# A change to a kernel

A Trainium2 kernel in Tile for eight cores. Each change is traced through the code before it is run; then its result is given, and at the end why.

## The inputs

From the reference program:

~~~python
kernel_name = 'mk_adaln_d1_jaxref_r8_8e0eb6'
~~~

The reference program's inputs, by name, type and shape, before any split over the cores:

~~~text
L0_attn_x: bfloat16 [8, 512, 128]
L0_attn_Wq: bfloat16 [128, 128]
L0_attn_bq: bfloat16 [128]
L0_attn_Wk: bfloat16 [128, 128]
L0_attn_bk: bfloat16 [128]
L0_attn_Wv: bfloat16 [128, 128]
L0_attn_bv: bfloat16 [128]
L0_attn_Wo: bfloat16 [128, 128]
L0_attn_bo: bfloat16 [128]
L0_attn_Wpk: bfloat16 [128, 128]
L0_attn_bpk: bfloat16 [128]
L0_attn_Wpq: bfloat16 [128, 128]
L0_attn_bpq: bfloat16 [128]
L0_attn_rel_emb: bfloat16 [128, 128]
L0_ffn_gate_w: bfloat16 [8, 128]
L0_ffn_expert_gate: bfloat16 [8, 352, 128]
L0_ffn_expert_up: bfloat16 [8, 352, 128]
L0_ffn_expert_down: bfloat16 [8, 128, 352]
L0_ffn_shared_gate: bfloat16 [352, 128]
L0_ffn_shared_up: bfloat16 [352, 128]
L0_ffn_shared_down: bfloat16 [128, 352]
L0_c: bfloat16 [8, 128]
L0_wmod: bfloat16 [128, 768]
~~~

## The kernel

This version passes the check below.

~~~python
import math
import numpy as np
import ml_dtypes
import concourse.bass as bass
import concourse.tile as tile
from concourse import mybir
from concourse.kernels.custom_comms.mesh import tile_mesh_allgather_device
BF = mybir.dt.bfloat16
F32 = mybir.dt.float32
AF = mybir.ActivationFunctionType
ALU = mybir.AluOpType
S = 1.0 / math.sqrt(24.0)
EPS = 1e-5
CORES = ("core_a", "core_b", "hbm")
G8 = [list(range(8))]
def input_shard_spec():
    return {"L0_attn_x": (CORES, None, None), "L0_c": (CORES, None)}
def _consts():
    p = np.arange(128)
    c = np.zeros((128, NC16), np.float32)
    c[:, 0:128] = np.eye(128)
    for w_ in range(2):
        z = c[:, 128 + 256 * w_:384 + 256 * w_].reshape(128, 16, 16)
        z[p, p // 8, p % 8] = 1.0
    c[:, 640:656] = (p[:, None] // 8 == np.arange(16)[None, :])
    f = c[:, 656:]
    f[:, 0:16] = (15 - p[:, None] // 8 == np.arange(16)[None, :])
    for j in range(2):
        for v in range(3):
            rows = p % 16 < 8
            if v < 2:
                rows = rows | (p % 16 == 8 + 2 * v) | (p % 16 == 9 + 2 * v)
            f[:, 16 + 3 * j + v] = ((p // 16) % 2 == j) & rows
    f[:, 22] = ((p % 16 == 8) | (p % 16 == 10))
    f[:, 23] = ((p % 16 == 9) | (p % 16 == 11))
    f[:, 24] = -0.5
    f[:, 25] = np.where(p < 32, 1.0, 0.0)
    f[:, 26] = np.where(p < 32, 0.0, 1.0)
    f[:, 32:40] = np.arange(8)[None, :]
    for r in range(128):
        f[32 * (r // 32) + 8, 40 + r] = 1.0
    return c.astype(ml_dtypes.bfloat16)
NC16 = 656 + 168
FAR = [(0, 192, 448, 0, 0), (2, 448, 512, 0, 0), (1, 320, 512, 0, 0), (2, 0, 192, 64, 1), (1, 0, 64, 192, 1), (3, 64, 320, 0, 1)]
BAND = [(0, 448, 512, 0, 0), (2, 192, 448, 0, 2), (0, 0, 192, 64, 2), (3, 320, 512, 0, 2), (1, 64, 320, 0, 2), (3, 0, 64, 192, 1)]
E = 384
def kernel(tc, ins, outs):
    nc = tc.nc
    out = outs[0]
    V, A, PE, GP, SP = nc.vector, nc.scalar, nc.tensor, nc.gpsimd, nc.sync
    c16d = nc.inline_tensor(_consts(), name="c16d")
    with tc.sbuf_pool(name="sb", bufs=1) as sb, tc.sbuf_pool(name="wk", bufs=3) as wk, \
            tc.psum_pool(name="pss", bufs=3) as pss, tc.psum_pool(name="psw", bufs=2) as psw, \
            tc.tile_pool(name="dr", bufs=1, space=bass.MemoryType.DRAM) as drp, tc.manual_schedule():
        def S2():
            return pss.tile([128, 2, 512], F32, tag="s", name="s")
        def W(dt=F32):
            return psw.tile([128, 512], dt, tag="w", name="w")
        def bias(i, n, eng):
            eng.dma_start(out=brow[:, i, :], in_=ins["L0_attn_" + n].rearrange("(o d) -> o d", o=1))
        nat = {n: sb.tile([128, 128], BF, name="nat" + n) for n in ("Wpk", "Wpq", "rel_emb", "Wq", "Wk", "Wv", "Wo")}
        def ldw(n, eng):
            eng.dma_start(out=nat[n][:], in_=ins["L0_attn_" + n][:, :])
        xt = sb.tile([128, 4, 128], BF, name="xt")
        brow = sb.tile([1, 6, 128], BF, name="brow")
        c16 = sb.tile([128, NC16], BF, name="c16")
        ccol = sb.tile([128, 1], BF, name="ccol")
        wmod = sb.tile([128, 768], BF, name="wmod")
        gwn = sb.tile([8, 128], BF, name="gwn")
        SP.dma_start(out=xt[:], in_=ins["L0_attn_x"][0].rearrange("(p t) d -> p t d", t=4))
        A.dma_start(out=c16[:], in_=c16d[:, :])
        ldw("rel_emb", SP)
        A.dma_start(out=ccol[:], in_=ins["L0_c"][:, :].rearrange("o k -> k o"))
        ldw("Wpk", SP)
        A.dma_start(out=wmod[:], in_=ins["L0_wmod"][:, :])
        ldw("Wpq", SP)
        ldw("Wq", SP)
        ldw("Wk", SP)
        ldw("Wv", SP)
        ldw("Wo", SP)
        bias(4, "bv", SP)
        bias(5, "bo", SP)
        SP.dma_start(out=gwn[:], in_=ins["L0_ffn_gate_w"][:, :])
        bias(2, "bpk", GP)
        bias(3, "bpq", GP)
        bias(0, "bq", GP)
        bias(1, "bk", GP)
        ident = c16[:, 0:128]
        ones = sb.tile([1, 512], BF, name="ones")
        wrm = sb.tile([128, 512], BF, name="wrm")
        V.memset(wrm[:], 0.0)
        V.memset(ones[:], 1.0)
        def warm(n):
            pw = W()
            for i in range(n):
                PE.matmul(pw[:], wrm[:, 0:128], wrm[:], start=True, stop=True)
        warm(10)
        cf = sb.tile([128, 40], F32, name="cf")
        V.tensor_copy(cf[:], c16[:, 656:696])
        sm = cf[:, 0:16]
        V.tensor_scalar(cf[:, 25:26], cf[:, 25:26], S, cf[:, 26:27], op0=ALU.mult, op1=ALU.add)
        fmask = cf[:, 16:22]
        mva = sb.tile([128, 4, 2], F32, name="mva")
        mvb = sb.tile([128, 4, 2], F32, name="mvb")
        bst = sb.tile([128, 8, 6], F32, name="bst")
        rsa = sb.tile([128, 4], F32, name="rsa")
        rsb = sb.tile([128, 4], F32, name="rsb")
        def rstd(mv, rs):
            V.tensor_scalar(rs[:], mv[:, :, 1], EPS, None, op0=ALU.add)
            GP.tensor_tensor(rs[:], rs[:], cf[:, 24:25].to_broadcast([128, 4]), op=ALU.pow)
        for t in range(4):
            V.bn_stats(bst[:, t, :], xt[:, t, :])
        for t in range(4):
            V.bn_aggr(mva[:, t, :], bst[:, t, :])
        rstd(mva, rsa)
        th = sb.tile([128, 1], F32, name="th")
        sc = sb.tile([128, 1], F32, name="sc")
        scb = sb.tile([128, 128], BF, name="scb")
        A.activation(th[:], ccol[:], AF.Tanh, scale=0.5)
        V.tensor_scalar(th[:], th[:], 1.0, 0.5, op0=ALU.add, op1=ALU.mult)
        V.tensor_tensor(sc[:], th[:], ccol[:], op=ALU.mult)
        V.tensor_copy(scb[:], sc[:, 0:1].to_broadcast([128, 128]))
        def tr(srcs):
            ps = W(BF)
            for i, s_ in enumerate(srcs):
                PE.transpose(ps[:, i * 128:(i + 1) * 128], s_, ident)
            return ps
        p1 = tr([nat["rel_emb"][:], nat["Wpk"][:], nat["Wpq"][:]])
        wpT = sb.tile([128, 3, 128], BF, name="wpT")
        A.copy(wpT[:], p1[:, 0:384].rearrange("p (a c) -> p a c", a=3))
        relT = wpT[:, 0, :]
        relR = sb.tile([128, 128], BF, name="relR")
        V.tensor_copy(relR[:, 0:1], p1[:, 127:128])
        V.tensor_copy(relR[:, 1:128], p1[:, 0:128][:, 126::-1])
        pm = W()
        for i in range(4):
            PE.matmul(pm[:, i:i + 1], brow[:, i, :], ones[:, 0:1], start=True, stop=True)
        for j, blk in enumerate((0, 1, 3, 4)):
            PE.matmul(pm[:, 4 + j:5 + j], wmod[:, blk * 128:(blk + 1) * 128], scb[:, 0:1], start=True, stop=True)
        warm(1)
        bmf = sb.tile([128, 10], F32, name="bmf")
        bcol = sb.tile([128, 2], BF, name="bcol")
        V.tensor_copy(bmf[:, 0:8], pm[:, 0:8])
        mcol = bmf[:, 4:8]
        ends = sb.tile([128, 4], F32, name="ends")
        ext = sb.tile([128, 2, E], BF, name="ext")
        dre = drp.tile([2, 128 * E], BF, name="dre")
        RT = [sb.tile([128, 16, E], BF, name=f"RT{w_}") for w_ in range(2)]
        RK, RQ = RT
        pt = S2()
        for w_ in range(2):
            PE.matmul(pt[:, w_, 0:128], wpT[:, 1 + w_, :], relT if w_ == 0 else relR[:], start=True, stop=True)
        pgt = [S2(), S2()]
        for b in range(4):
            for w_ in range(2):
                PE.matmul(pgt[b // 2][32 * w_:32 * w_ + 32, b % 2, :], ones[:, 0:32], brow[:, w_, :].unsqueeze(1).to_broadcast([1, 4, 128]),
                          start=True, stop=False, skip_group_check=True)
        V.tensor_scalar(bmf[:, 8:9], bmf[:, 3:4], S, None, op0=ALU.mult)
        for w_ in range(2):
            ps = pt[:, w_, 0:128]
            mul = (1.0, S)[w_]
            bc = bmf[:, 2 + w_:3 + w_]
            V.tensor_scalar(ends[:, 2 * w_:2 * w_ + 2], ps[:, 0:128:127] if w_ == 0 else ps[:, 127::-127], bc, mul, op0=ALU.add, op1=ALU.mult)
            V.tensor_tensor(c16[:, 128 + 256 * w_:384 + 256 * w_].rearrange("p (h e) -> p h e", e=16)[:, :, 9 - w_:12 - w_:2],
                            c16[:, 640:656].unsqueeze(2).to_broadcast([128, 16, 2]),
                            ends[:, 2 * w_:2 * w_ + 2].unsqueeze(1).to_broadcast([128, 16, 2]), op=ALU.mult)
        V.tensor_copy(bcol[:], bmf[:, 0:2])
        V.tensor_scalar(bmf[:, 5:8:2], bmf[:, 5:8:2], 1.0, None, op0=ALU.add)
        Zq, Zk = c16[:, 128:384], c16[:, 384:640]
        pz = W()
        PE.matmul(pz[:, 0:256], nat["Wq"][:], Zq, start=True, stop=True)
        PE.matmul(pz[:, 256:512], nat["Wk"][:], Zk, start=True, stop=True)
        pad = sb.tile([128, 2, 16, 16], BF, name="pad")
        A.copy(pad[:], pz[:].rearrange("p (w h e) -> p w h e", w=2, h=16))
        pcol = W()
        for w_ in range(2):
            for X in range(2):
                PE.matmul(pcol[:, 2 * w_ + X:2 * w_ + X + 1], (Zq, Zk)[w_][:, X * 128:X * 128 + 128], bcol[:, w_:w_ + 1], start=True, stop=True)
        col = sb.tile([128, 4], F32, name="col")
        xn = sb.tile([128, 4, 128], BF, name="xn")
        for t in range(4):
            V.tensor_scalar(xn[:, t, :], xt[:, t, :], mva[:, t, 0:1], rsa[:, t:t + 1], op0=ALU.subtract, op1=ALU.mult)
        ph = tr([xn[:, t, :] for t in range(4)])
        hT = sb.tile([128, 512], BF, name="hT")
        V.tensor_scalar(hT[:].rearrange("c (p t) -> c t p", t=4), ph[:].rearrange("c (t p) -> c t p", t=4),
                        mcol[:, 1:2], mcol[:, 0:1], op0=ALU.mult, op1=ALU.add)
        V.tensor_scalar(col[:, 0:2], pcol[:, 0:2], S, cf[:, 22:23], op0=ALU.mult, op1=ALU.add)
        V.tensor_scalar(col[:, 2:4], pcol[:, 2:4], cf[:, 23:24], None, op0=ALU.add)
        for w_ in range(2):
            ps = pt[:, w_, 0:128]
            lo, hi = (0, 1) if w_ == 0 else (3, 2)
            A.activation(ext[:, w_, 0:128], ends[:, lo:lo + 1].to_broadcast([128, 128]), AF.Copy)
            A.activation(ext[:, w_, 256:384], ends[:, hi:hi + 1].to_broadcast([128, 128]), AF.Copy)
            A.activation(ext[:, w_, 128:256], ps, AF.Identity, scale=(1.0, S)[w_], bias=bmf[:, (2, 8)[w_]:(3, 9)[w_]])
            SP.dma_start(out=dre[w_].rearrange("(d h c) -> h d c", d=8, h=16), in_=ext[:, w_, :])
        gp_ = sb.tile([128, 16, 16, 8], BF, tag="gp", name="gp_")[0:64]
        for b in range(16):
            for w_ in range(2):
                PE.matmul(pgt[b // 8][32 * w_:32 * w_ + 32, b // 4 % 2, b % 4 * 128:b % 4 * 128 + 128], hT[:, b:512:16], pad[:, w_, :, 0:8],
                          start=False, stop=True, skip_group_check=True)
        for b4 in range(4):
            o_ = gp_[:, :, 12 - 4 * b4:16 - 4 * b4, :][:, :, ::-1, :]
            i_ = pgt[b4 // 2][0:64, b4 % 2, :].rearrange("a (b h d) -> a h b d", b=4, h=16)
            if b4 // 2:
                A.activation(o_, i_, AF.Copy, scale=cf[0:64, 25:26])
            else:
                V.tensor_scalar(o_, i_, cf[0:64, 25:26], None, op0=ALU.mult)
        def table_read(w_, X):
            src = dre[w_]
            n = 8 * E if X == 0 else 8 * E - 16
            SP.dma_start(out=RT[w_][:].rearrange("p h x -> p (h x)")[:, X * 8 * E:X * 8 * E + n],
                         in_=bass.AP(src.tensor, src.offset + (1 - w_) + X * 8 * E, [[1, 16], [16 * E, 8], [1, n]]))
        for X in range(2):
            for w_ in range(2):
                table_read(w_, X)
        qx = [sb.tile([128, 512], BF, name=f"q{X}") for X in range(2)]
        kx = [sb.tile([128, 512], BF, name=f"k{X}") for X in range(2)]
        kv = [sb.tile([128, 6, 512], BF, name=f"kv{X}") for X in range(2)]
        pqk = [None, None]
        def proj(X):
            pqk[X] = (W(), W())
            for w_ in range(2):
                PE.matmul(pqk[X][w_][:], pad[:, w_, X * 8:X * 8 + 8, :].rearrange("p h c -> p (h c)"), hT[:], start=True, stop=True)
        proj(0)
        A.activation(qx[0][:], pqk[0][0][:], AF.Identity, scale=S, bias=col[:, 0:1])
        V.tensor_scalar(kx[0][:], pqk[0][1][:], col[:, 2:3], None, op0=ALU.add)
        for jv in (0, 1, 3, 4):
            V.tensor_scalar(kv[0][:, jv, :], kx[0][:], fmask[:, jv:jv + 1], None, op0=ALU.mult)
        MK = sb.tile([128, 48, 256], BF, tag="MK", name="MK")
        vaug = sb.tile([128, 4, 16, 32], BF, name="vaug")
        for z in range(4):
            GP.memset(MK[:, 16 + 4 * z:20 + 4 * z, :].rearrange("p s x -> p (s x)").bitcast(F32), 0.0)
        GP.memset(vaug[:].bitcast(F32), 0.0)
        GP.memset(vaug[:, :, :, 8:9], 1.0)
        P = sb.tile([128, 16, 1024], BF, tag="P", name="P")
        pbt = {}
        def qk(ps, X, i, pieces, last):
            g, j = i // 2, i % 2
            for ip, (kt, q0, q1, col_, v) in enumerate(pieces):
                c0 = (kt % 2) * 256 + col_
                yield lambda ip=ip, kt=kt, q0=q0, q1=q1, c0=c0, v=v: PE.matmul(
                    ps[:, kt // 2, c0:c0 + q1 - q0], kv[X][32 * g:32 * g + 32, 3 * j + v, kt * 128:kt * 128 + 128],
                    qx[X][32 * g:32 * g + 32, q0:q1], start=(ip < 2), stop=last, skip_group_check=True)
        def zipped(*gens):
            for fs in zip(*gens):
                for f in fs:
                    f()
        def exp_far(ps, X, i):
            A.activation(P[:, X * 8 + i, :], ps[:].rearrange("p b x -> p (b x)"), AF.Exp)
        def pos(ps, X, i):
            h = X * 8 + i
            if (X, i // 4) not in pbt:
                pbt[X, i // 4] = wk.tile([128, 4, 1024], BF, tag="pb", name="pb", bufs=2)
            for B in range(2):
                for jj in range(16):
                    kts = [k for k in (2 * B, 2 * B + 1) if 0 <= 8 * k - 4 + jj < 32]
                    a0 = 8 * kts[0] - 4 + jj
                    o_ = ps[:, B, :].rearrange("p (k w) -> p k w", k=2)[:, kts[0] - 2 * B:kts[-1] + 1 - 2 * B, 16 * jj:16 * jj + 16]
                    r_ = MQ[:, :, h * 32 + a0:h * 32 + a0 + 8 * (len(kts) - 1) + 1:8].rearrange("p b k -> p k b")
                    PE.matmul(o_, RK[:, h, 240 - 16 * jj:368 - 16 * jj], r_, start=False, stop=False, skip_group_check=True)
            for kt in range(4):
                w0, w1 = (64 if kt == 0 else 0), (192 if kt == 3 else 256)
                for s in range(2):
                    for c in range(4):
                        x0 = 112 - 32 * c - 16 * s
                        PE.matmul(ps[32 * c:32 * c + 32, kt // 2, (kt % 2) * 256 + w0:(kt % 2) * 256 + w1],
                                  MK[:, 16 * s:16 * s + 32, h * 16 + 4 * kt + c], RQ[:, h, x0 + w0:x0 + w1],
                                  start=False, stop=True, skip_group_check=True)
            A.activation(pbt[X, i // 4][:, i % 4, :], ps[:].rearrange("p b x -> p (b x)"), AF.Exp)
        def far2(X, i, i2):
            pa, pb = S2(), S2()
            zipped(qk(pa, X, i, FAR, True), qk(pb, X, i2, FAR, True))
            exp_far(pa, X, i)
            exp_far(pb, X, i2)
        def band_far(X, i, X2, i2):
            pa, pb = S2(), S2()
            zipped(qk(pa, X, i, BAND, False), qk(pb, X2, i2, FAR, True))
            exp_far(pb, X2, i2)
            pos(pa, X, i)
        def band2(X, i, i2):
            pa, pb = S2(), S2()
            zipped(qk(pa, X, i, BAND, False), qk(pb, X, i2, BAND, False))
            pos(pa, X, i)
            pos(pb, X, i2)
        C = sb.tile([128, 2, 512], BF, name="C")
        MQ = sb.tile([128, 16, 512], BF, tag="MQ", name="MQ")
        for w_ in range(2):
            pc_ = W(BF)
            for h in range(16):
                PE.transpose(pc_[:, h * 32:h * 32 + 32], gp_[32 * w_:32 * w_ + 32, h].rearrange("a b d -> a (b d)"),
                             ident[32 * w_:32 * w_ + 32, 32 * w_:32 * w_ + 32])
            if w_ == 0:
                V.tensor_copy(C[:, 0, :], pc_[:])
            else:
                V.tensor_copy(C[:, 1, :].rearrange("p (s x) -> p x s", s=2), pc_[:].rearrange("p (x s) -> p x s", s=2))
        p2 = tr([nat["Wv"][:]])
        wvT = sb.tile([128, 128], BF, name="wvT")
        V.tensor_copy(wvT[:], p2[:, 0:128])
        far2(0, 0, 2)
        def exp_q(X, b):
            V.tensor_scalar(MQ[:, b, X * 256:X * 256 + 256], C[:, 0, X * 256:X * 256 + 256], sm[:, b:b + 1], None, op0=ALU.mult)
        def exp_k(X, b, eng):
            o_, i_ = MK[:, b:b + 33:32, X * 128:X * 128 + 128], C[:, 1, :].rearrange("p (s x) -> p s x", s=2)[:, :, X * 128:X * 128 + 128]
            if eng is A:
                A.mul(o_, i_, sm[:, b:b + 1])
            else:
                eng.tensor_scalar(o_, i_, sm[:, b:b + 1], None, op0=ALU.mult)
        for b in range(16):
            exp_q(0, b)
        pv_ = W()
        PE.matmul(pv_[:], ones[:, 0:128], brow[:, 4, :].unsqueeze(1).to_broadcast([1, 4, 128]), start=True, stop=False, skip_group_check=True)
        for t in range(4):
            PE.matmul(pv_[:, t * 128:(t + 1) * 128], hT[:, t * 128:(t + 1) * 128], wvT[:], start=False, stop=True, skip_group_check=True)
        for b in range(6):
            exp_k(0, b, A)
        for jv in (2, 5):
            V.tensor_scalar(kv[0][:, jv, :], kx[0][:], fmask[:, jv:jv + 1], None, op0=ALU.mult)
        for b in range(6, 16):
            exp_k(0, b, V)
        V.tensor_copy(vaug[:, :, :, 0:8], pv_[:].rearrange("p (t h d) -> p t h d", t=4, d=8))
        proj(1)
        A.activation(qx[1][:], pqk[1][0][:], AF.Identity, scale=S, bias=col[:, 1:2])
        A.activation(kx[1][:], pqk[1][1][:], AF.Identity, bias=col[:, 3:4])
        for jv in (0, 1, 3, 4):
            V.tensor_scalar(kv[1][:, jv, :], kx[1][:], fmask[:, jv:jv + 1], None, op0=ALU.mult)
        for jv in (2, 5):
            V.tensor_scalar(kv[1][:, jv, :], kx[1][:], fmask[:, jv:jv + 1], None, op0=ALU.mult)
        for b in range(16):
            exp_q(1, b)
        for b in range(16):
            exp_k(1, b, V)
        wgT = sb.tile([128, 9 * 352], BF, name="wgT")
        wuT = sb.tile([128, 9 * 352], BF, name="wuT")
        wdT = sb.tile([128, 3, 9 * 128], BF, name="wdT")
        for dst, en, sn in ((wgT, "expert_gate", "shared_gate"), (wuT, "expert_up", "shared_up")):
            SP.dma_start_transpose(out=dst[:, 0:2816], in_=ins["L0_ffn_" + en].rearrange("e h d -> (e h) d"))
            SP.dma_start_transpose(out=dst[:, 2816:3168], in_=ins["L0_ffn_" + sn][:, :])
        for c, c0 in enumerate((0, 128, 224)):
            SP.dma_start_transpose(out=wdT[:, c, 0:1024], in_=ins["L0_ffn_expert_down"].rearrange("e d h -> (e d) h")[:, c0:c0 + 128])
            SP.dma_start_transpose(out=wdT[:, c, 1024:1152], in_=ins["L0_ffn_shared_down"][:, c0:c0 + 128])
        gab = sb.tile([128, 256], F32, name="gab")
        gsg = sb.tile([128, 256], F32, name="gsg")
        xg = sb.tile([128, 4, 128], F32, name="xg")
        woG = sb.tile([128, 128], BF, name="woG")
        gwT = sb.tile([128, 8], F32, name="gwT")
        idf = sb.tile([128, 128], F32, name="idf")
        def late_setup():
            pg = W()
            PE.matmul(pg[:, 0:128], scb[:], wmod[:, 256:384], start=True, stop=True)
            PE.matmul(pg[:, 128:256], scb[:], wmod[:, 640:768], start=True, stop=True)
            PE.matmul(pg[:, 256:384], ones[:, 0:128], brow[:, 5, :], start=True, stop=True)
            V.tensor_copy(gab[:], pg[:, 0:256])
            V.tensor_scalar(gsg[:], gab[:], 0.0, 2.0, op0=ALU.is_ge, op1=ALU.mult)
            V.tensor_scalar(gsg[:], gsg[:], -1.0, None, op0=ALU.add)
            V.scalar_tensor_tensor(gab[:], gab[:], -1.0, gab[:], op0=ALU.mult, op1=ALU.max)
            V.scalar_tensor_tensor(gab[:], gab[:], 0.25, gsg[:], op0=ALU.max, op1=ALU.mult)
            V.tensor_tensor(gsg[:, 0:128], gab[:, 0:128], pg[:, 256:384], op=ALU.mult)
            GP.tensor_tensor(xg[:], xt[:], gsg[:, 0:128].unsqueeze(1).to_broadcast([128, 4, 128]), op=ALU.add)
            pw_ = tr([nat["Wo"][:]])
            V.tensor_tensor(woG[:], pw_[:, 0:128], gab[:, 0:128], op=ALU.mult)
            GP.tensor_copy(idf[:], ident)
            GP.memset(wdT[0:32, 2, :], 0.0)
            pgw = W(BF)
            PE.transpose(pgw[:, 0:8], gwn[:], ident[0:8, 0:8])
            V.tensor_copy(gwT[:], pgw[:, 0:8])
        ctx = sb.tile([128, 4, 128], BF, name="ctx")
        def pv(X, gq):
            po = W()
            n = 0
            for src, pieces in ((None, FAR), (pbt[X, gq], BAND)):
                for (kt, q0, q1, col_, v) in pieces:
                    for c in range(4):
                        h = X * 8 + gq * 4 + c
                        c0 = kt * 256 + col_
                        PE.matmul(po[32 * c:32 * c + 32, q0:q1], vaug[:, kt, h, :], (P[:, h, c0:c0 + q1 - q0] if src is None else src[:, c, c0:c0 + q1 - q0]),
                                  start=(n == 0), stop=(n == 11), skip_group_check=True)
                    n += 1
            cu = wk.tile([128, 512], BF, tag="cu", name="cu")
            V.tensor_copy(cu[:], po[:])
            return cu
        def pv_fin(X, gq, cu):
            pt_ = tr([cu[:, t * 128:(t + 1) * 128] for t in range(4)])
            ptv = pt_[:].rearrange("p (t c e) -> p t c e", t=4, c=4)
            rc = wk.tile([128, 4, 4], F32, tag="rc", name="rc")
            V.reciprocal(rc[:], ptv[:, :, :, 8])
            h = X * 8 + gq * 4
            V.tensor_tensor(ctx[:, :, h * 8:h * 8 + 32].rearrange("p t (c d) -> p t c d", c=4), ptv[:, :, :, 0:8],
                            rc[:].unsqueeze(3).to_broadcast([128, 4, 4, 8]), op=ALU.mult)
        mates = [(0, 3), (0, 5), (0, 1), (0, 4), (0, 7), (0, 6), (1, 0), (1, 1), (1, 2), (1, 3), (1, 4), (1, 5), (1, 6), (1, 7)]
        cus = {}
        for n, mate in enumerate(mates):
            band_far(n // 8, n % 8, *mate)
            if n == 2:
                late_setup()
            if n in (4, 8, 12):
                cus[n] = pv((n - 4) // 8, (n - 4) // 4 % 2)
            if n in (5, 9, 13):
                pv_fin((n - 5) // 8, (n - 5) // 4 % 2, cus[n - 1])
        band2(1, 6, 7)
        c3_ = pv(1, 1)
        dm = sb.tile([128, 1], BF, name="dm")
        A.activation(dm[:], pbt[1, 1][:, 3, 1023:1024], AF.Silu)
        warm(2)
        pv_fin(1, 1, c3_)
        warm(2)
        pc = tr([ctx[:, t, :] for t in range(4)])
        ctxT = sb.tile([128, 512], BF, name="ctxT")
        V.tensor_copy(ctxT[:], pc[:])
        po = S2()
        x2 = sb.tile([128, 4, 128], F32, name="x2")
        xh = sb.tile([128, 2, 512], F32, tag="gp", name="xh")
        xn2 = xh[:, 0].rearrange("p (t d) -> p t d", t=4)
        for t in range(4):
            PE.matmul(po[:, t // 2, (t % 2) * 128:(t % 2) * 128 + 128], ctxT[:, t:512:4], woG[:], start=True, stop=True)
        warm(6)
        for t in range(4):
            V.tensor_tensor(x2[:, t, :], po[:, t // 2, (t % 2) * 128:(t % 2) * 128 + 128], xg[:, t, :], op=ALU.add)
            V.bn_stats(bst[:, 4 + t, :], x2[:, t, :])
        for t in range(4):
            V.bn_aggr(mvb[:, t, :], bst[:, 4 + t, :])
        rstd(mvb, rsb)
        warm(8)
        for t in range(4):
            V.tensor_scalar(xn2[:, t, :], x2[:, t, :], mvb[:, t, 0:1], rsb[:, t:t + 1], op0=ALU.subtract, op1=ALU.mult)
        ph2 = W()
        for t in range(4):
            PE.transpose(ph2[:, t * 128:(t + 1) * 128], xn2[:, t, :], idf[:])
        h2f = xh[:, 1]
        h2 = sb.tile([128, 512], BF, name="h2")
        A.activation(h2[:], ph2[:], AF.Identity, scale=mcol[:, 3:4], bias=mcol[:, 2:3])
        V.tensor_scalar(h2f, ph2[:], mcol[:, 3:4], mcol[:, 2:3], op0=ALU.mult, op1=ALU.add)
        acc = W()
        chunks = [(e, c, c0) for e in (8, 0, 1, 2, 3, 4, 5, 6, 7) for c, c0 in enumerate((0, 128, 224))]
        FF = sb.tile([128, 8, 2, 512], BF, tag="MQ", name="FF")
        XE = sb.tile([128, 8, 512], BF, tag="MK", name="XE")
        CB = sb.tile([128, 3, 512], BF, name="CB")
        comb = sb.tile([128, 4, 8], BF, name="comb")
        units = [chunks[i:i + 2] for i in range(0, 27, 2)]
        Hs = {}
        def router():
            pl = W()
            for t in range(4):
                PE.matmul(pl[:, t * 8:t * 8 + 8], h2f[:, t * 128:(t + 1) * 128], gwT[:], start=True, stop=True)
            lg = sb.tile([128, 4, 8], F32, name="lg")
            srt = sb.tile([128, 4, 8], F32, name="srt")
            idx = sb.tile([128, 4, 8], mybir.dt.uint32, name="idx")
            fi = sb.tile([128, 4, 2], F32, name="fi")
            wt = sb.tile([128, 4, 2], F32, name="wt")
            df = sb.tile([128, 4], F32, name="df")
            oh = sb.tile([128, 2, 4, 8], F32, name="oh")
            V.tensor_copy(lg[:], pl[:, 0:32].rearrange("p (t e) -> p t e", e=8))
            for t in range(4):
                V.max(srt[:, t, :], lg[:, t, :])
            V.tensor_tensor(df[:], srt[:, :, 1], srt[:, :, 0], op=ALU.subtract)
            A.activation(df[:], df[:], AF.Tanh, scale=0.5)
            for t in range(4):
                V.max_index(idx[:, t, :], srt[:, t, :], lg[:, t, :])
            V.tensor_copy(fi[:], idx[:, :, 0:2])
            for k in range(2):
                V.tensor_tensor(oh[:, k], cf[:, 32:40].unsqueeze(1).to_broadcast([128, 4, 8]), fi[:, :, k:k + 1].to_broadcast([128, 4, 8]), op=ALU.is_equal)
            V.tensor_scalar(wt[:, :, 0], df[:], -0.5, 0.5, op0=ALU.mult, op1=ALU.add)
            V.tensor_scalar(wt[:, :, 1], df[:], 0.5, 0.5, op0=ALU.mult, op1=ALU.add)
            V.scalar_tensor_tensor(df[:], wt[:, :, 0], 1e-20, wt[:, :, 1], op0=ALU.add, op1=ALU.add)
            V.reciprocal(df[:], df[:])
            V.tensor_tensor(wt[:], wt[:], df[:].unsqueeze(2).to_broadcast([128, 4, 2]), op=ALU.mult)
            for k in range(2):
                V.tensor_tensor(oh[:, k], oh[:, k], wt[:, :, k:k + 1].to_broadcast([128, 4, 8]), op=ALU.mult)
            V.tensor_tensor(comb[:], oh[:, 0], oh[:, 1], op=ALU.add)
        def make_xe(e):
            pe_ = W()
            for t in range(4):
                PE.matmul(pe_[:, t * 128:(t + 1) * 128], comb[:, t, e:e + 1].to_broadcast([128, 128]), ident, start=True, stop=True)
            A.copy(CB[:, e % 3, :], pe_[:])
            if e > 0:
                GP.tensor_tensor(XE[:, e, :], h2[:], CB[:, e % 3, :], op=ALU.mult)
        def gate_up(u):
            n = len(units[u])
            pg_, pu_ = S2(), S2()
            for i, (e, c, c0) in enumerate(units[u]):
                PE.matmul(pg_[:, i, :], wgT[:, e * 352 + c0:e * 352 + c0 + 128], h2[:], start=True, stop=True)
            for i, (e, c, c0) in enumerate(units[u]):
                PE.matmul(pu_[:, i, :], wuT[:, e * 352 + c0:e * 352 + c0 + 128], h2[:] if e in (0, 8) else XE[:, e, :], start=True, stop=True)
            ga_ = FF[:, u % 3]
            A.activation(ga_[:, 0:n, :], pg_[:, 0:n, :], AF.Silu)
            Hs[u] = FF[:, 3 + u % 5]
            if u == 0:
                router()
            V.tensor_tensor(Hs[u][:, 0:n, :], ga_[:, 0:n, :], pu_[:, 0:n, :], op=ALU.mult)
        def scale0(u):
            for i, (e, c, c0) in enumerate(units[u]):
                if e == 0:
                    GP.tensor_tensor(Hs[u][:, i, :], Hs[u][:, i, :], CB[:, 0, :], op=ALU.mult)
        nd = [0]
        def down(u):
            for i, (e, c, c0) in enumerate(units[u]):
                for t in range(4):
                    PE.matmul(acc[:, t * 128:(t + 1) * 128], Hs[u][:, i, t * 128:(t + 1) * 128], wdT[:, c, e * 128:(e + 1) * 128],
                              start=(nd[0] == 0), stop=(nd[0] >= 104), skip_group_check=True)
                    nd[0] += 1
        gate_up(0)
        gate_up(1)
        down(0)
        gate_up(2)
        warm(3)
        make_xe(1)
        make_xe(0)
        make_xe(2)
        gate_up(3)
        scale0(1)
        scale0(2)
        make_xe(3)
        gate_up(4)
        down(3)
        gate_up(5)
        down(1)
        make_xe(4)
        down(4)
        gate_up(6)
        down(2)
        down(5)
        make_xe(5)
        for u in range(7, 14):
            gate_up(u)
            if u in (8, 10):
                make_xe(u // 2 + 2)
            down(u - 1)
        down(13)
        res = sb.tile([128, 4, 128], BF, name="res")
        rf = sb.tile([128, 4, 128], F32, name="rf")
        V.tensor_tensor(rf[:], acc[:].rearrange("p (t d) -> p t d", t=4), gab[:, 128:256].unsqueeze(1).to_broadcast([128, 4, 128]), op=ALU.mult)
        V.tensor_tensor(res[:], rf[:], x2[:], op=ALU.add)
        every = sb.tile([128, 8, 512], BF, tag="P", name="every")
        tile_mesh_allgather_device(tc, every[:], res[:].rearrange("p t d -> p (t d)"), "R p f -> S p R f", replica_groups=G8)
        SP.dma_start(out=out.rearrange("b (p t) d -> p b (t d)", t=4), in_=every[:])
~~~

## The check

Each version is built for the chip and then run in the instruction-level simulator with its race detector on. The run must end, and the outputs must be finite and agree with the reference within bounds. A version can fail by a data race, a semaphore race, a deadlock, NaN or inf, wrong values, a read of memory that it has not written, or a refusal by the build. The simulator fills memory that was never written with NaN and refuses most reads of bytes that still belong to an earlier tile. Tile gives a tile its slot at its first write; tiles of one tag take their slots in the order in which the code first writes them, while other ready work may be reordered; a deadlock over slots is found when the kernel is built. The race detector takes semaphore waits and drains, with what follows from them, as order. Queue order serves between TensorE's matmuls and transposes, except in the row-tile case below; on another engine it does not order a compute instruction's write after an earlier compute instruction's read, whatever the distance. It also counts as data races, when nothing orders them, two engines on one PSUM bank and 32-partition quadrant, reads included; two matmuls from different row tiles of one tiling mode into one bank and quadrant; and two Pool instructions in which different Q7 cores both read or both write the same 16 partitions, the cores being counted from each operand's start partition. A wait on an engine's compute instruction covers its earlier compute instructions. Most reads of SBUF or PSUM bytes last written under another tensor's name are refused, padding included.

## Change 1, to the kernel above

~~~diff
--- before.py
+++ after.py
@@ -27,15 +27,16 @@
     f[:, 0:16] = (15 - p[:, None] // 8 == np.arange(16)[None, :])
     for j in range(2):
         for v in range(3):
-            rows = p % 16 < 8
+            rows = (p % 16 < 8) | (p % 16 == 12)
             if v < 2:
                 rows = rows | (p % 16 == 8 + 2 * v) | (p % 16 == 9 + 2 * v)
             f[:, 16 + 3 * j + v] = ((p // 16) % 2 == j) & rows
     f[:, 22] = ((p % 16 == 8) | (p % 16 == 10))
-    f[:, 23] = ((p % 16 == 9) | (p % 16 == 11))
+    f[:, 23] = ((p % 16 == 9) | (p % 16 == 11) | (p % 16 == 12))
     f[:, 24] = -0.5
     f[:, 25] = np.where(p < 32, 1.0, 0.0)
     f[:, 26] = np.where(p < 32, 0.0, 1.0)
+    f[:, 27] = 0.5
     f[:, 32:40] = np.arange(8)[None, :]
     for r in range(128):
         f[32 * (r // 32) + 8, 40 + r] = 1.0
@@ -50,10 +51,16 @@
     V, A, PE, GP, SP = nc.vector, nc.scalar, nc.tensor, nc.gpsimd, nc.sync
     c16d = nc.inline_tensor(_consts(), name="c16d")
     with tc.sbuf_pool(name="sb", bufs=1) as sb, tc.sbuf_pool(name="wk", bufs=3) as wk, \
-            tc.psum_pool(name="pss", bufs=3) as pss, tc.psum_pool(name="psw", bufs=2) as psw, \
+            tc.psum_pool(name="pss", bufs=2) as pss, tc.psum_pool(name="psf", bufs=1) as psf, tc.psum_pool(name="psw", bufs=2) as psw, \
             tc.tile_pool(name="dr", bufs=1, space=bass.MemoryType.DRAM) as drp, tc.manual_schedule():
         def S2():
             return pss.tile([128, 2, 512], F32, tag="s", name="s")
+        def F2():
+            return psf.tile([128, 2, 512], F32, tag="f", name="f")
+        rot = [0]
+        def R2():
+            rot[0] += 1
+            return F2() if rot[0] % 3 == 0 else S2()
         def W(dt=F32):
             return psw.tile([128, 512], dt, tag="w", name="w")
         def bias(i, n, eng):
@@ -147,7 +154,7 @@
         dre = drp.tile([2, 128 * E], BF, name="dre")
         RT = [sb.tile([128, 16, E], BF, name=f"RT{w_}") for w_ in range(2)]
         RK, RQ = RT
-        pt = S2()
+        pt = F2()
         for w_ in range(2):
             PE.matmul(pt[:, w_, 0:128], wpT[:, 1 + w_, :], relT if w_ == 0 else relR[:], start=True, stop=True)
         pgt = [S2(), S2()]
@@ -249,8 +256,6 @@
             A.activation(P[:, X * 8 + i, :], ps[:].rearrange("p b x -> p (b x)"), AF.Exp)
         def pos(ps, X, i):
             h = X * 8 + i
-            if (X, i // 4) not in pbt:
-                pbt[X, i // 4] = wk.tile([128, 4, 1024], BF, tag="pb", name="pb", bufs=2)
             for B in range(2):
                 for jj in range(16):
                     kts = [k for k in (2 * B, 2 * B + 1) if 0 <= 8 * k - 4 + jj < 32]
@@ -266,22 +271,28 @@
                         PE.matmul(ps[32 * c:32 * c + 32, kt // 2, (kt % 2) * 256 + w0:(kt % 2) * 256 + w1],
                                   MK[:, 16 * s:16 * s + 32, h * 16 + 4 * kt + c], RQ[:, h, x0 + w0:x0 + w1],
                                   start=False, stop=True, skip_group_check=True)
+        def exp_band(ps, X, i):
+            if (X, i // 4) not in pbt:
+                pbt[X, i // 4] = wk.tile([128, 4, 1024], BF, tag="pb", name="pb", bufs=2)
             A.activation(pbt[X, i // 4][:, i % 4, :], ps[:].rearrange("p b x -> p (b x)"), AF.Exp)
         def far2(X, i, i2):
-            pa, pb = S2(), S2()
+            pa, pb = F2(), S2()
             zipped(qk(pa, X, i, FAR, True), qk(pb, X, i2, FAR, True))
             exp_far(pa, X, i)
             exp_far(pb, X, i2)
         def band_far(X, i, X2, i2):
-            pa, pb = S2(), S2()
+            pb, pa = F2(), S2()
             zipped(qk(pa, X, i, BAND, False), qk(pb, X2, i2, FAR, True))
             exp_far(pb, X2, i2)
             pos(pa, X, i)
+            exp_band(pa, X, i)
         def band2(X, i, i2):
             pa, pb = S2(), S2()
             zipped(qk(pa, X, i, BAND, False), qk(pb, X, i2, BAND, False))
             pos(pa, X, i)
+            exp_band(pa, X, i)
             pos(pb, X, i2)
+            exp_band(pb, X, i2)
         C = sb.tile([128, 2, 512], BF, name="C")
         MQ = sb.tile([128, 16, 512], BF, tag="MQ", name="MQ")
         for w_ in range(2):
@@ -358,13 +369,42 @@
             GP.tensor_tensor(xg[:], xt[:], gsg[:, 0:128].unsqueeze(1).to_broadcast([128, 4, 128]), op=ALU.add)
             pw_ = tr([nat["Wo"][:]])
             V.tensor_tensor(woG[:], pw_[:, 0:128], gab[:, 0:128], op=ALU.mult)
-            GP.tensor_copy(idf[:], ident)
             GP.memset(wdT[0:32, 2, :], 0.0)
             pgw = W(BF)
             PE.transpose(pgw[:, 0:8], gwn[:], ident[0:8, 0:8])
             V.tensor_copy(gwT[:], pgw[:, 0:8])
+        flag = sb.tile([1, 1], mybir.dt.int32, name="flag")
+        sq = sb.tile([128, 16, 16, 8], BF, name="sq")
+        sqe = sb.tile([128, 2, 128], BF, name="sqe")
+        n2 = sb.tile([64, 256], F32, name="n2")
+        n1 = sb.tile([64, 16], F32, name="n1")
+        nm = sb.tile([16, 4], F32, name="nm")
+        bt = sb.tile([16, 4], F32, name="bt")
+        bm = sb.tile([1, 2], F32, name="bm")
+        def bound1():
+            GP.tensor_tensor(sq[0:64], gp_, gp_, op=ALU.mult)
+            V.tensor_tensor(sqe[:], ext[:, :, 128:256], ext[:, :, 128:256], op=ALU.mult)
+        def bound2():
+            V.tensor_reduce(n2[:], sq[0:64].rearrange("a h b d -> a (h b) d"), axis=mybir.AxisListType.X, op=ALU.add)
+            V.tensor_reduce(n1[:], n2[:].rearrange("a (h b) -> a h b", h=16), axis=mybir.AxisListType.X, op=ALU.max)
+        def bound3():
+            pn = W()
+            PE.transpose(pn[0:16, 0:64], n1[:], idf[0:64, 0:64])
+            PE.matmul(pn[0:16, 128:384], c16[:, 640:656], sqe[:].rearrange("p w r -> p (w r)"), start=True, stop=True)
+            V.tensor_reduce(nm[:, 0:2], pn[0:16, 0:64].rearrange("h (w a) -> h w a", w=2), axis=mybir.AxisListType.X, op=ALU.max)
+            V.tensor_reduce(nm[:, 2:4], pn[0:16, 128:384].rearrange("h (w r) -> h w r", w=2), axis=mybir.AxisListType.X, op=ALU.max)
+            V.tensor_tensor(bt[:, 0:2], nm[:, 1:3], nm[:, 0:1].to_broadcast([16, 2]), op=ALU.mult)
+            V.tensor_tensor(bt[:, 2:3], nm[:, 1:2], nm[:, 3:4], op=ALU.mult)
+            V.tensor_scalar(bt[:, 0:3], bt[:, 0:3], 1.02, 1e-12, op0=ALU.mult, op1=ALU.add)
+            GP.tensor_tensor(bt[:, 0:3], bt[:, 0:3], cf[0:16, 27:28].to_broadcast([16, 3]), op=ALU.pow)
+            V.tensor_reduce(bt[:, 3:4], bt[:, 0:3], axis=mybir.AxisListType.X, op=ALU.add)
+        def bound4():
+            pn = W()
+            PE.transpose(pn[0:1, 0:16], bt[:, 3:4], idf[0:16, 0:16])
+            V.tensor_reduce(bm[:, 0:1], pn[0:1, 0:16], axis=mybir.AxisListType.X, op=ALU.max)
+            V.tensor_scalar(flag[:], bm[:, 0:1], 75.0, None, op0=ALU.is_gt)
         ctx = sb.tile([128, 4, 128], BF, name="ctx")
-        def pv(X, gq):
+        def pv(X, gq, cu=None):
             po = W()
             n = 0
             for src, pieces in ((None, FAR), (pbt[X, gq], BAND)):
@@ -375,7 +415,8 @@
                         PE.matmul(po[32 * c:32 * c + 32, q0:q1], vaug[:, kt, h, :], (P[:, h, c0:c0 + q1 - q0] if src is None else src[:, c, c0:c0 + q1 - q0]),
                                   start=(n == 0), stop=(n == 11), skip_group_check=True)
                     n += 1
-            cu = wk.tile([128, 512], BF, tag="cu", name="cu")
+            if cu is None:
+                cu = wk.tile([128, 512], BF, tag="cu", name="cu")
             V.tensor_copy(cu[:], po[:])
             return cu
         def pv_fin(X, gq, cu):
@@ -386,18 +427,70 @@
             h = X * 8 + gq * 4
             V.tensor_tensor(ctx[:, :, h * 8:h * 8 + 32].rearrange("p t (c d) -> p t c d", c=4), ptv[:, :, :, 0:8],
                             rc[:].unsqueeze(3).to_broadcast([128, 4, 4, 8]), op=ALU.mult)
+        def exact_softmax(cu_last):
+            mx = P[:, 0:4, :].rearrange("p a x -> p (a x)").bitcast(F32).rearrange("p (X b i e) -> p X b i e", X=2, b=4, i=8)
+            stage = P[:, 4:8, :].rearrange("p a x -> p (a x)").bitcast(F32).rearrange("p (n b x) -> p n b x", n=2, b=2)
+            V.memset(mx, 0.0)
+            V.memset(mx[:, :, :, :, 12:13], -3.0e38)
+            for X in range(2):
+                for i in range(8):
+                    for k, (pieces, off) in enumerate(((FAR, 1), (BAND, 3))):
+                        ps = S2()
+                        for f in qk(ps, X, i, pieces, k == 0):
+                            f()
+                        if k:
+                            pos(ps, X, i)
+                        V.tensor_copy(stage[:, k], ps[:])
+                        for B in range(2):
+                            pt_ = W()
+                            for n in range(4):
+                                PE.transpose(pt_[:, n * 128:n * 128 + 128], stage[:, k, B, n * 128:n * 128 + 128], idf[:])
+                            tm = wk.tile([128, 4], F32, tag="tm", name="tm", bufs=2)
+                            V.tensor_reduce(tm[:], pt_[:].rearrange("p (n x) -> p n x", n=4), axis=mybir.AxisListType.X, op=ALU.max)
+                            for n in range(4):
+                                b_ = (2 * B + n // 2 + n % 2 + off) % 4
+                                V.tensor_tensor(mx[:, X, b_, i, 12:13], mx[:, X, b_, i, 12:13], tm[:, n:n + 1], op=ALU.max)
+            V.tensor_scalar(mx, mx, -1.0, None, op0=ALU.mult)
+            for X in range(2):
+                pt_ = W()
+                for b_ in range(4):
+                    PE.transpose(pt_[:, b_ * 128:b_ * 128 + 128], mx[:, X, b_].rearrange("p i e -> p (i e)"), idf[:])
+                V.tensor_tensor(qx[X][:, 64:512], qx[X][:, 64:512], pt_[:, 0:448], op=ALU.add)
+                V.tensor_tensor(qx[X][:, 0:64], qx[X][:, 0:64], pt_[:, 448:512], op=ALU.add)
+            pbt.clear()
+            for X in range(2):
+                for gq in range(2):
+                    for j in range(2):
+                        far2(X, 4 * gq + j, 4 * gq + 2 + j)
+                    for j in range(2):
+                        band2(X, 4 * gq + j, 4 * gq + 2 + j)
+                    if (X, gq) == (1, 1):
+                        pv(1, 1, cu_last)
+                    else:
+                        pv_fin(X, gq, pv(X, gq))
         mates = [(0, 3), (0, 5), (0, 1), (0, 4), (0, 7), (0, 6), (1, 0), (1, 1), (1, 2), (1, 3), (1, 4), (1, 5), (1, 6), (1, 7)]
         cus = {}
         for n, mate in enumerate(mates):
             band_far(n // 8, n % 8, *mate)
             if n == 2:
+                GP.tensor_copy(idf[:], ident)
+                bound1()
+            if n == 6:
                 late_setup()
+                bound2()
+            if n == 7:
+                bound3()
+            if n == 10:
+                bound4()
             if n in (4, 8, 12):
                 cus[n] = pv((n - 4) // 8, (n - 4) // 4 % 2)
             if n in (5, 9, 13):
                 pv_fin((n - 5) // 8, (n - 5) // 4 % 2, cus[n - 1])
         band2(1, 6, 7)
         c3_ = pv(1, 1)
+        over = nc.values_load(flag[0:1, 0:1], min_val=0, max_val=1)
+        with tc.If(over == 1):
+            exact_softmax(c3_)
         dm = sb.tile([128, 1], BF, name="dm")
         A.activation(dm[:], pbt[1, 1][:, 3, 1023:1024], AF.Silu)
         warm(2)
@@ -406,7 +499,7 @@
         pc = tr([ctx[:, t, :] for t in range(4)])
         ctxT = sb.tile([128, 512], BF, name="ctxT")
         V.tensor_copy(ctxT[:], pc[:])
-        po = S2()
+        po = F2()
         x2 = sb.tile([128, 4, 128], F32, name="x2")
         xh = sb.tile([128, 2, 512], F32, tag="gp", name="xh")
         xn2 = xh[:, 0].rearrange("p (t d) -> p t d", t=4)
@@ -475,7 +568,7 @@
                 GP.tensor_tensor(XE[:, e, :], h2[:], CB[:, e % 3, :], op=ALU.mult)
         def gate_up(u):
             n = len(units[u])
-            pg_, pu_ = S2(), S2()
+            pg_, pu_ = R2(), R2()
             for i, (e, c, c0) in enumerate(units[u]):
                 PE.matmul(pg_[:, i, :], wgT[:, e * 352 + c0:e * 352 + c0 + 128], h2[:], start=True, stop=True)
             for i, (e, c, c0) in enumerate(units[u]):
~~~

### Trace

1. The hunks, in order.
 - `_consts`: row `p % 16 == 12` joins all `fmask` columns and column 23, and column 27 becomes 0.5.
 - Pools: `pss` goes from 3 to 2 bufs, and `psf` (tag `f`, bufs 1), `F2` and `R2` are new.
 - `pt` moves to `F2`.
 - `pos` loses its exp, which becomes `exp_band`. `far2` and `band_far` take one `F2` and one `S2`.
 - `late_setup` loses the `idf` copy. New tiles are `flag`, `sq`, `sqe`, `n2`, `n1`, `nm`, `bt`, `bm`, with `bound1` to `bound4`.
 - `pv` takes an optional `cu`.
 - `exact_softmax` is new, with `mx` and `stage` carved from `P`.
 - The main loop calls the bound stages. `values_load` and `tc.If(over == 1)` come before `dm`.
 - The late `po` uses `F2`, and `gate_up` uses `R2`.

2. Constants. Does row 12 disturb the scores? `Zq`/`Zk` hold e = 0..7 plus the end columns 9 and 11 or 8 and 10, so `pad` column 12 is zero. `qx` row 12 is 0·S + `col`, and column 22 marks only rows 8 and 10, so it stays 0. `kx` row 12 is 0 + 1. The product is 0·1. Column 27 lies inside `c16[:, 656:696]`, which `cf` copies. Both close.

3. PSUM space and rotation. `pss` takes 2·2 banks, `psf` 2 and `psw` 2, which makes 8, exactly the size the Trainium skill's PSUM page gives. `pt` holds `f` until the `ext` activations; the next `f` tile is `pa` of `far2`, written after them in the code. `pgt` holds both `s` slots until the `gp_` evacuations, ahead of `far2`'s `pb`. In `band_far`, `pb` is read by `exp_far` and `pa` by `exp_band`, both before the next call. `R2` gives S,S for u=0, F,S for u=1, S,F for u=2, and S,S again for u=3. Each reused slot's reader is traced earlier. No cycle.

4. SBUF. Growth is `sq` 4096, `n2` 1024, `sqe` 512, and about 256 for the small tiles: under 6 KiB. The listed tiles come to roughly 199 KiB with it, against about 208 KiB usable. The margin exceeds 5 KiB, so this closes.

5. Bound stages. `bound1` runs at n=2, after `idf` is copied. `gp_` is read on partitions 0–63, which the evacuations wrote; `xh`, which shares tag `gp`, is first written after the loop. `n2` is 64×256 and `n1` is 64×16. In `bound3`, `n1` [64,16] goes to `pn[0:16, 0:64]`, fp32 with fp32 identity; the matmul of `c16[:, 640:656]` with `sqe` gives 16×256 in columns 128:384. Both start at row 0, so no different row tiles arise. The second start clears bits, not data, per the same PSUM page. `bt` columns 0 to 2 are written before the pow and the reduce. Pool operands all start at partition 0, so each core stays on its own 16 partitions. `bound4` transposes [16,1] into [1,16] and writes `flag` as int32. All legal.

6. `late_setup` at n=6. `idf` is no longer copied there, but n=2 wrote it first. `gab`, `xg`, `woG` and `gwT` are used only after the loop. Its `W` tiles are drained in order with no other `W` tile held. Closes.

7. `exact_softmax`, shapes. The `If` body is built even when `flag` is 0 at run time. `P` is [128,16,1024] bf16.
 - `stage`: `P[:, 4:8, :]` is 4·1024 = 4096 bf16, 2048 fp32 after the bitcast. With `n=2, b=2`, x = 2048/4 = 512. `V.tensor_copy(stage[:, k], ps[:])` copies [128,2,512] into [128,2,512]. This agrees, and it confirms that the bitcast halves the count.
 - `mx`: `P[:, 0:4, :]` is likewise 2048 fp32. With `X=2, b=4, i=8`, e = 2048/64 = 32, not 16.

8. Is e = 32 harmless? The memset of `mx[:, :, :, :, 12:13]` and the `tensor_tensor` max on `12:13` are in range with [128,1] operands. Then comes `PE.transpose(pt_[:, b_ * 128:b_ * 128 + 128], mx[:, X, b_].rearrange("p i e -> p (i e)"), idf[:])`. For X=0, b_=0 the input is [128, 8·32] = [128, 256]. Its transpose has 256 rows and 128 columns. The destination is `pt_[:, 0:128]`, which is [128, 128].

9. Could the call still be legal with the data as the stationary operand? In this code `tr` feeds [128,128] inputs, and the `gp_` transposes feed [32,128] with a 32×32 identity into [128,32], so the input's free size becomes the output's partitions. Here that is 256. The Trainium skill's TensorE page fixes the stationary operand at 128×128, and memory has 128 partitions. Swapping the operands does not help: 256 columns cannot fit the 128-wide output. The consumer confirms the intent: `qx[X]` has 128 rows, 8 heads of 16, so `i e` should total 128. The operand shape is illegal for every X and b_, during tracing, before any simulated instruction.

10. Remaining places. `pv(1, 1, cu_last)` writes the old `cu` tile, so `pv_fin(1, 1, c3_)` reads one name on both paths. The three new `cu` tiles in the body need slots while `c3_` stays live; from a free pool, the two others serve after each `pv_fin`. Strict rotation would put the third on `c3_`'s slot, which the printed lines do not settle.

11. `pbt.clear()` also runs as Python while building. `band2` then stores a new `pbt[1, 1]`. After the `If`, `A.activation(dm[:], pbt[1, 1][:, 3, 1023:1024], AF.Silu)` names the tile made inside the body. With `flag` 0, its bytes were never written under that name; the old `pbt[1, 1]` wrote them. That would be a refused read, but only if a built kernel reached the simulator with the branch untaken.

12. Ranking. The [128,256] transpose into [128,128] is met while the kernel is built and does not depend on input or schedule. The `dm` read comes later, at run time, and only on the untaken path. The forecast is a build refusal over the transpose operand, caused by `mx` taking four rows of `P` where the layout needs two.

Verdict before the run: the build refuses it (chance of passing: 4 in 100).

### Result

The version was refused by the build.

~~~text
AssertionError: matmul output partition dimension mismatch: expected 256 (lhsT free dimension), but got 128
~~~

## Trying a fix

Steps 7 to 9 found the refusal: 256 is `i e` as 8·32 in the transpose of `mx`, 128 the partitions of `pt_`. Two rows of `P` give e = 16. Step 11's `dm` read also needs a source both paths write. Reusing `cu_last` removes step 10's question about slots.

~~~diff
--- before.py
+++ after.py
@@ -429,5 +429,5 @@
                             rc[:].unsqueeze(3).to_broadcast([128, 4, 4, 8]), op=ALU.mult)
         def exact_softmax(cu_last):
-            mx = P[:, 0:4, :].rearrange("p a x -> p (a x)").bitcast(F32).rearrange("p (X b i e) -> p X b i e", X=2, b=4, i=8)
+            mx = P[:, 0:2, :].rearrange("p a x -> p (a x)").bitcast(F32).rearrange("p (X b i e) -> p X b i e", X=2, b=4, i=8)
             stage = P[:, 4:8, :].rearrange("p a x -> p (a x)").bitcast(F32).rearrange("p (n b x) -> p n b x", n=2, b=2)
             V.memset(mx, 0.0)
@@ -468,5 +468,5 @@
                         pv(1, 1, cu_last)
                     else:
-                        pv_fin(X, gq, pv(X, gq))
+                        pv_fin(X, gq, pv(X, gq, cu_last))
         mates = [(0, 3), (0, 5), (0, 1), (0, 4), (0, 7), (0, 6), (1, 0), (1, 1), (1, 2), (1, 3), (1, 4), (1, 5), (1, 6), (1, 7)]
         cus = {}
@@ -493,5 +493,5 @@
             exact_softmax(c3_)
         dm = sb.tile([128, 1], BF, name="dm")
-        A.activation(dm[:], pbt[1, 1][:, 3, 1023:1024], AF.Silu)
+        A.activation(dm[:], c3_[:, 511:512], AF.Silu)
         warm(2)
         pv_fin(1, 1, c3_)
~~~

`mx` now holds 1024 fp32 values, so each transpose is 128 by 128 and row 12 of each head meets its query. `c3_` is written before the branch and rewritten inside it under one name, so `dm` reads written bytes either way. No space is added. What remains at risk is the rest of the branch body, never built so far: slots of `s`, `f` and `pb` across the `If`, and the detector's view of its accesses. Chance of passing: 72 in 100.

The patched version passed the check.

The run confirms that all three edits together build and pass; none was tested alone, whether the arm was taken is not shown, and the patched version was not run on a chip. The patch cures the fault. `dm` now waits for the copy into `c3_`, and inside the arm the copy into `cu_last` in each later `pv` must follow the transposes of the previous `pv_fin`, which read it.

## Why change 1 failed

The rule comes from the message: a transpose's input is the stationary operand, and its free size must equal the output's partitions. The Trainium skill's TensorE page agrees, since `lhsT.T @ rhs` has one output row per stationary column. The flag plays no part, because the arm is traced whatever `over` would be. Before the change, every transpose took an input of 128 columns, and none took its input from `P`.

On a chip. The build refuses this version, so no program exists and nothing reaches a chip.

The trace in hindsight. Steps 7 to 9 decided it, and they hold. Step 11's second fault, `dm` reading a `pbt[1, 1]` made inside the arm, was never reached in the failing version; the patched version lacks it, since `dm` reads `c3_`. Step 10 left open whether a third `cu` tile in the arm could meet the live `c3_` slot. The patched version makes no such tile there, so its pass does not answer that doubt. The arm's numbers are not shown by either result.

To carry over. When a buffer is carved from another by bitcast and a rearrange with one size left free, compute that free size and carry it to each matmul or transpose that flattens it, in a conditional arm too, since the build traces that arm.
